# A change to a kernel

A Trainium2 kernel in raw Bass. Each change is traced through the code before it is run; then its result is given, and at the end why.

## The inputs

From the reference program:

~~~python
kernel_name = 'mk_decoder_postln_d1_seqx_r8_c2a7f1'
~~~

The reference program's inputs, by name, type and shape:

~~~text
x: float32 [16, 128, 128]
ctx_1024: float32 [16, 128, 128]
mask_1x1xSxS2_fk0: float32 [1, 1, 128, 128]
L0_attn_time_decay: float32 [128]
L0_attn_time_mix_k: float32 [1, 1, 128]
L0_attn_time_mix_v: float32 [1, 1, 128]
L0_attn_time_mix_r: float32 [1, 1, 128]
L0_attn_Wk: float32 [128, 128]
L0_attn_Wv: float32 [128, 128]
L0_attn_Wr: float32 [128, 128]
L0_attn_Wo: float32 [128, 128]
L0_attn_ln_g: float32 [128]
L0_attn_ln_b: float32 [128]
L0_xattn_Wq: float32 [128, 128]
L0_xattn_Wk: float32 [128, 128]
L0_xattn_Wv: float32 [128, 128]
L0_xattn_Wo: float32 [128, 128]
L0_xattn_bo: float32 [128]
L0_ffn_W_exp: float32 [128, 512]
L0_ffn_b_exp: float32 [512]
L0_ffn_up_weights: float32 [9, 256, 2, 2]
L0_ffn_up_bias: float32 [512]
L0_ffn_down_weights: float32 [9, 256, 2, 2]
L0_ffn_W_con: float32 [512, 128]
L0_ffn_b_con: float32 [128]
L0_ffn_down_bias: float32 [128]
~~~

## The kernel

This version passes the check below. Parts that the changes do not touch are left out, as marked.

~~~python
from contextlib import ExitStack
import concourse.bass as bass
from concourse import mybir
FP32 = mybir.dt.float32
BF16 = mybir.dt.bfloat16
ALU = mybir.AluOpType
ACT = mybir.ActivationFunctionType
AX = mybir.AxisListType
def decoder_program(nc, x, ctx_t, mask, mask_t, weights, columns, rows, w_exp_t, w_con,
                    up_local, down_local, up_cross, down_cross, out):
    P = 128
    B = x.shape[0]
    C = x.shape[2]
    T = x.shape[1]
    GB = 4
    G = B // GB
    GT = GB * T
    H = 16
    D = C // H
    HQ = 4
    NQ = H // HQ
    VW = D + 1
    STRIP = 32
    FB = w_exp_t.shape[1]
    LOCAL = 7
    EPS = 1e-5
    DEN_EPS = 1e-8
    MASKED = -1000000000.0
    QK_SCALE = float(D) ** -0.5
    PAIRS = [(0, 0), (0, 1), (0, 2), (1, 0), (1, 1), (2, 0)]
    RUNS = [[(n, p[0], 1) for n, p in enumerate(PAIRS)], [(0, 0, 3), (3, 0, 2), (5, 0, 1)]]
    SHIFT_ROW = len(PAIRS) * D
    NS = 3
    SK = 96
    C_DECAY, C_MIXK, C_MIXV, C_MIXR, C_G, C_B, C_UPB = range(7)
    W_K, W_V, W_R, W_O, X_Q, X_K, X_V, X_O = range(8)
    UP_AT = 3
    DOWN_AT = 8
    HIDDEN_AT = (11, 15)
    OUT_AT = (14, 18)
    ctx = ExitStack()
    with ctx:
        def sb(name, shape, dt=FP32):
            return ctx.enter_context(nc.sbuf_tensor(name, shape, dt))
        def sem(name):
            return ctx.enter_context(nc.semaphore(name))
        w_sb = sb("w_sb", [P, 8, C])
        col = sb("col", [P, columns.shape[1]])
        row = sb("row", [P, 3, C])
        row_ffn = sb("row_ffn", [P, C])
        ident = sb("ident", [P, P])
# ... lines 52 to 78 left out
        ekv, den, num, gated = early[:, 0, :], early[:, 1, :], early[:, 2, :], early[:, 3:5, :]
        zt = sb("zt", [P, 2, GT])
        part = [sb(f"part_{s}", [P, 2, 3, GT], BF16) for s in "qk"]
        rest = sb("rest", [P, 2, GT])
# ... lines 83 to 106 left out
        spill = [nc.dram_tensor(f"spill_{s}", [G, 3, P, GT], BF16, kind="Internal").ap() for s in "qk"]
        bank = [ctx.enter_context(nc.psum_tensor(f"bank{i}", [P, 512], FP32)) for i in range(8)]
# ... lines 109 to 115 left out
        const_ok = sem("const_ok")
        dve_const = sem("dve_const")
        decay_ok = sem("decay_ok")
        bias_ok = sem("bias_ok")
        dve_own = sem("dve_own")
        pool_own = sem("pool_own")
        stats_ok = sem("stats_ok")
        rstd_ok = sem("rstd_ok")
        z0_ok = sem("z0_ok")
        t0_ok = sem("t0_ok")
        xn_ok = sem("xn_ok")
        mixw_ok = sem("mixw_ok")
        proj_ok = sem("proj_ok")
        ek_ok = sem("ek_ok")
        er_raw = sem("er_raw")
        er_ok = sem("er_ok")
        ekv_ok = sem("ekv_ok")
        num_ok = sem("num_ok")
        gated_ok = sem("gated_ok")
        y_ok = sem("y_ok")
        res1_ok = sem("res1_ok")
        stats1_ok = sem("stats1_ok")
        rstd1_ok = sem("rstd1_ok")
        z1_ok = sem("z1_ok")
        xres1_ok = sem("xres1_ok")
        t1_ok = sem("t1_ok")
        zt1_ok = sem("zt1_ok")
        q_ok = sem("q_ok")
        q_first = sem("q_first")
        q_rest = sem("q_rest")
        q_second = sem("q_second")
        q_third = sem("q_third")
        kc_ok = sem("kc_ok")
        k_first = sem("k_first")
        k_rest = sem("k_rest")
        k_second = sem("k_second")
        k_third = sem("k_third")
        vc_ok = sem("vc_ok")
        v_ok = sem("v_ok")
        stack_in = [[sem(f"stack_{s}_in{i}") for i in range(2)] for s in "qk"]
        spilled = [[sem(f"spilled_{s}{g}") for g in range(G)] for s in "qk"]
# ... lines 157 to 202 left out
        def tok(g):
            return slice(g * GT, (g + 1) * GT)
        def grp(g):
            return slice(g * GB, (g + 1) * GB)
        def head_tok(s, b, h):
            g, t = divmod(b, GB)
            return stack[s][0:SK, g % 2, h, t * T:(t + 1) * T]
        def quads(ap):
            return ap.rearrange("p (h t) -> p h t", h=HQ)
        block = ctx.enter_context(nc.Block())
        @block.sync
        def _(sp):
            def load(dst, src, s):
                sp.dma_start(dst, src).then_inc(s, 16)
            x_tok = x.rearrange("b t c -> t b c")
            load(x_sb[:, grp(0), :], x_tok[:, grp(0), :], x_in[0])
            load(col[:], columns, col_in)
            load(w_sb[:], weights, w_in)
            load(ctx_sb[:, 0, :], ctx_t[:, tok(0)], ctx_in[0])
            load(x_sb[:, grp(1), :], x_tok[:, grp(1), :], x_in[1])
            load(mask_sb[:], mask, mask_in)
            load(mask_t_sb[:], mask_t, mask_in)
            load(ctx_sb[:, 1, :], ctx_t[:, tok(1)], ctx_in[1])
            for i in range(3):
                load(row[:, i, :], rows[i:i + 1, :].broadcast_to([P, C]), row_in)
            for g in range(2, G):
                load(x_sb[:, grp(g), :], x_tok[:, grp(g), :], x_in[g])
            load(wexp_sb[:], w_exp_t, ffn_in)
            load(wcon_sb[:], w_con, ffn_in)
# ... lines 232 to 235 left out
            def load_ctx(g):
                sp.wait_ge(kc_ok, g - 1)
                sp.wait_ge(vc_ok, g - 1)
                load(ctx_sb[:, g % 2, :], ctx_t[:, tok(g)], ctx_in[g])
            def spill_parts(s, g):
                sp.wait_ge([q_third, k_third][s], g + 1)
                sp.dma_start(spill[s][g].rearrange("n p t -> p n t"), part[s][:, g % 2, :, :]).then_inc(spilled[s][g], 16)
            def stack_rows(s, g):
# ... lines 244 to 254 left out
            def shift_rows(b):
                g, t = divmod(b, GB)
                sp.wait_ge(shiftt_sb, b + 1)
                for n in range(NS):
                    sp.dma_start(stack[0][SHIFT_ROW + n:SHIFT_ROW + n + 1, g % 2, :, t * T:(t + 1) * T],
                                 shift_t[n * H:(n + 1) * H, b % 2, :]).then_inc(shift_in[b % 2], 16)
            def pad_rows(s):
                sp.wait_ge(stack_filled[s], 1)
                sp.dma_start(stack[s][SHIFT_ROW:SK, 1, :, :], stack[s][SHIFT_ROW:SK, 0, :, :]).then_inc(pad_in[s], 16)
# ... lines 264 to 285 left out
            for g in range(G):
                sp.wait_ge(z3_ok, g + 1)
                sp.dma_start(out_tok[:, grp(g), :], z[:, grp(g), :]).then_inc(out_done, 16)
            sp.wait_ge(out_done, 16 * G)
        @block.gpsimd
        def _(pool):
            chain = [0]
            def link(ins):
                chain[0] += 1
                ins.then_inc(pool_own, 1)
                pool.wait_ge(pool_own, chain[0])
            nc.gpsimd.memset(ident[:], 0.0).then_inc(ident_0, 1)
            nc.gpsimd.memset(ident_bf[:], 0.0).then_inc(ident_0, 1)
            pool.wait_ge(ident_0, 2)
            for m in (ident, ident_bf):
                nc.gpsimd.affine_select(out=m[:], in_=m[:], compare_op=ALU.not_equal, fill=1.0, base=0,
# ... lines 302 to 304 left out
            nc.gpsimd.memset(one_col[:], 1.0).then_inc(const_ok, 1)
            pool.wait_ge(const_ok, 3)
            def rstd_of(k, bs, last):
                n = bs.stop - bs.start
                r, m = rstd[:, k, bs], nmr[:, k, bs]
                link(nc.gpsimd.tensor_scalar(r, mv[:, bs, 1], EPS, None, ALU.add))
                link(nc.gpsimd.tensor_tensor(r, r, neg_half[:, 0:n], ALU.pow))
                link(nc.gpsimd.tensor_tensor(m, mv[:, bs, 0], r, ALU.mult))
                nc.gpsimd.tensor_scalar(m, m, -1.0, 0.0, ALU.mult, ALU.add).then_inc(last, 1)
            def gate(g):
                pool.wait_ge(num_ok, g + 1)
                if g >= 2:
                    pool.wait_ge(y_ok, g - 1)
                nc.gpsimd.tensor_tensor(gated[:, g % 2, :], num, den, ALU.mult).then_inc(gated_ok, 1)
            def third_part(s, g, rest_s, second, third):
                pool.wait_ge(second, g + 1)
                nc.gpsimd.tensor_tensor(part[s][:, g % 2, 2, :], rest[:, s, :], part[s][:, g % 2, 1, :],
                                        ALU.subtract).then_inc(third, 1)
            def add_row(g, r, done):
                nc.gpsimd.tensor_tensor(xres[:, grp(g), :], z[:, grp(g), :],
                                        r.to_broadcast([P, GB, C]), ALU.add).then_inc(done, 1)
            def stack_fill(s, half):
                two_ones = 1.0 + 0x3F80 * 2.0 ** -23
                nc.gpsimd.memset(stack[s][0:SK, half, :, :].rearrange("p h t -> p (h t)").bitcast(FP32),
                                 two_ones if s == 1 else 0.0).then_inc(stack_filled[s], 1)
            def local_up():
                pool.wait_ge(ffn_in, 96)
                at = 0
                for k in range(LOCAL):
                    n = 2 ** k
                    w = local_w[:, 0, at:at + 2 * n * FB].rearrange("p (f o j) -> p f o j", f=FB, o=2)
                    dst = local_m[0][k % 2][:, 0:2 * n * FB].rearrange("p (f o j) -> p f o j", f=FB, o=2)
                    src = local_m[0][(k + 1) % 2][:, 0:n * FB].rearrange("p (f j) -> p f j", f=FB)
                    for o in range(2):
                        if k == 0:
                            ins = nc.gpsimd.tensor_copy(dst[:, :, o, :], w[:, :, o, :])
                        else:
                            ins = nc.gpsimd.tensor_tensor(dst[:, :, o, :], w[:, :, o, :], src, ALU.mult)
                        if k == LOCAL - 1:
                            ins.then_inc(local_ok, 1)
                        elif o == 1:
                            link(ins)
                        else:
                            link(ins)
                    at += 2 * n * FB
            def local_down():
                at = 0
                for k in range(LOCAL - 1, -1, -1):
                    n = 2 ** (LOCAL - 1 - k)
                    w = local_w[:, 1, at:at + 2 * n * FB].rearrange("p (f i) -> p f i", i=2)
                    dst = local_m[1][k % 2][:, 0:2 * n * FB].rearrange("p (f i) -> p f i", i=2)
                    src = local_m[1][(k + 1) % 2][:, 0:n * FB]
                    for i in range(2):
                        if k == LOCAL - 1:
                            ins = nc.gpsimd.tensor_copy(dst[:, :, i], w[:, :, i])
                        else:
                            ins = nc.gpsimd.tensor_tensor(dst[:, :, i], w[:, :, i], src, ALU.mult)
                        if k == 0:
                            ins.then_inc(local_ok, 1)
                        else:
                            link(ins)
                    at += 2 * n * FB
            stack_fill(1, 0)
            stack_fill(0, 0)
            for s in range(-1, G + 3):
                if 0 <= s - 2 < G:
                    pool.wait_ge(stats1_ok, s - 1)
                    rstd_of(1, grp(s - 2), rstd1_ok)
                if 0 <= s + 1 < G:
                    pool.wait_ge(stats_ok, s + 2)
                    rstd_of(0, grp(s + 1), rstd_ok)
                if 0 <= s - 1 < G:
                    third_part(1, s - 1, k_rest, k_second, k_third)
                    gate(s - 1)
                if 0 <= s - 3 < G:
                    third_part(0, s - 3, q_rest, q_second, q_third)
                if 0 <= s - 2 < G:
                    pool.wait_ge(z1_ok, GB * (s - 1))
                    if s == 2:
                        pool.wait_ge(row_in, 48)
                    add_row(s - 2, row[:, 0:1, :], xres1_ok)
            local_up()
            local_down()
            def cross(side, src, stage, dst, last):
                s = 2 ** stage
                n = src.shape[-1]
                other = hidden[:].rearrange("p f t -> p (f t)")[:, 0:FB * n].rearrange("p (f c) -> p f c", f=FB)
                for b in range(FB):
                    bit = (b >> stage) & 1
                    lo, hi = b & ~s, b | s
                    pair = (b >> 1) if stage == 0 else (b & 1)
                    c0 = 8 * stage + 4 * pair + (2 * bit if side == 0 else bit)
                    c1 = c0 + (1 if side == 0 else 2)
                    nc.gpsimd.tensor_scalar(dst[:, b, :], src[:, lo, :], cross_w[:, side, c0:c0 + 1], 0.0,
                                            ALU.mult, ALU.add).then_inc(pool_own, 1)
                    nc.gpsimd.tensor_scalar(other[:, b, :], src[:, hi, :], cross_w[:, side, c1:c1 + 1], 0.0,
                                            ALU.mult, ALU.add).then_inc(pool_own, 1)
                    chain[0] += 2
                pool.wait_ge(pool_own, chain[0])
                ins = nc.gpsimd.tensor_tensor(dst, dst, other, ALU.add)
                if last is not None:
                    ins.then_inc(last, 1)
                    pool.wait_ge(last, 1)
                else:
                    link(ins)
            pool.wait_ge(local_ok, 4)
            cross(1, wcon_sb, 1, down_cross_m[:, 0], None)
            cross(1, down_cross_m[:, 0], 0, down_cross_m[:, 1], downc_ok)
            pool.wait_ge(uplocal_sb, 2)
            cross(0, up_rows, 0, up_cross_m[:, 0], None)
            cross(0, up_cross_m[:, 0], 1, up_cross_m[:, 1], upc_ok)
            link(nc.gpsimd.tensor_tensor(row_ffn[:], row[:, 1, :], row[:, 2, :], ALU.add))
            for b in range(B):
                pool.wait_ge(stats2_ok, b + 1)
                rstd_of(2, slice(b, b + 1), rstd2_ok)
                if b % GB == GB - 1:
                    pool.wait_ge(z2_ok, b + 1)
                    add_row(b // GB, row_ffn[:, None, :], xres2_ok)
                if b in (10, 14):
                    pool.wait_ge(stats3_ok, (b - 10) // GB + 1)
                    rstd_of(3, grp((b - 10) // GB), rstd3_ok)
            for g in range(2, G):
                pool.wait_ge(stats3_ok, g + 1)
                rstd_of(3, grp(g), rstd3_ok)
        @block.vector
        def _(dve):
            chain = [0]
            def link(ins):
                chain[0] += 1
                ins.then_inc(dve_own, 1)
                dve.wait_ge(dve_own, chain[0])
            def norm_stats(src, bs, done):
                for b in range(bs.start, bs.stop):
                    ins = nc.vector.bn_stats(stats[:, b, :], src[:, b, :])
                    ins.then_inc(dve_own, 1)
                    chain[0] += 1
                dve.wait_ge(dve_own, chain[0])
                for b in range(bs.start, bs.stop):
                    ins = nc.vector.bn_aggr(mv[:, b, :], stats[:, b, :])
                    if b < bs.stop - 1:
                        ins.then_inc(dve_own, 1)
                        chain[0] += 1
                dve.wait_ge(dve_own, chain[0])
                ins.then_inc(done, 1)
            nc.vector.memset(v_sb[:, :, :, D:VW], 1.0).then_inc(dve_const, 1)
            nc.vector.memset(decay_row[:], 1.0).then_inc(dve_const, 1)
            dve.wait_ge(dve_const, 2)
            def scale_weights():
                dve.wait_ge(col_in, 16)
# ... lines 454 to 461 left out
                ins.then_inc(mixw_ok, 1)
            def wkv(g):
                e = g % 2
                if g == 0:
                    dve.wait_ge(decay_ok, 1)
                    link(nc.vector.tensor_scalar(decay_row[:], decay_row[:], decay[:, 0:1], None, ALU.mult))
                    link(nc.vector.memset(decay_row[:, :, 0:1], 0.0))
                dr = decay_row[:].rearrange("p b t -> p (b t)")
                dve.wait_ge(ek_ok, g + 1)
                dve.wait_ge(proj_ok, 3 * g + 2)
                if g >= 1:
                    dve.wait_ge(gated_ok, g)
                nc.vector.tensor_tensor(ekv, ek[:, e, :], bank[2][:], ALU.mult).then_inc(ekv_ok, 1)
                link(nc.vector.tensor_tensor_scan(den, dr, ek[:, e, :], 0.0, ALU.mult, ALU.add))
                dve.wait_ge(ekv_ok, g + 1)
                link(nc.vector.tensor_tensor_scan(num, dr, ekv, 0.0, ALU.mult, ALU.add))
                dve.wait_ge(er_ok, g + 1)
                link(nc.vector.scalar_tensor_tensor(den, den, DEN_EPS, er[:, e, :], ALU.add, ALU.mult))
                nc.vector.reciprocal(den, den).then_inc(num_ok, 1)
            def split(s, g, psum, scale, first, rest_s, third):
                p, r = part[s][:, g % 2], rest[:, s, :]
                dve.wait_ge(first, g + 1)
                if g >= 1:
                    dve.wait_ge(third, g)
                nc.vector.scalar_tensor_tensor(r, psum, scale, p[:, 0, :], ALU.mult,
                                               ALU.subtract).then_inc(rest_s, 1)
            def residual1(g):
                dve.wait_ge(y_ok, g + 1)
                nc.vector.tensor_tensor(x_sb[:, grp(g), :], x_sb[:, grp(g), :],
                                        bank[4][:].rearrange("p (b c) -> p b c", b=GB), ALU.add).then_inc(res1_ok, 1)
                dve.wait_ge(res1_ok, g + 1)
                norm_stats(x_sb, grp(g), stats1_ok)
            for s in range(-2, G + 3):
                if 0 <= s - 2 < G:
                    residual1(s - 2)
                if 0 <= s - 3 < G:
                    dve.wait_ge(q_ok, s - 2)
                    split(0, s - 3, bank[6][:], QK_SCALE, q_first, q_rest, q_third)
                if 0 <= s - 1 < G:
                    wkv(s - 1)
                if 0 <= s + 2 < G:
                    dve.wait_ge(x_in[s + 2], 16)
                    norm_stats(x_sb, grp(s + 2), stats_ok)
                if s == -2:
                    scale_weights()
                if 0 <= s < G:
                    dve.wait_ge(kc_ok, s + 1)
                    split(1, s, bank[7][:], 1.0, k_first, k_rest, k_third)
                if s == 0:
                    dve.wait_ge(mask_in, 32)
                    for m, b in ((mask_sb, bias_q), (mask_t_sb, bias_k)):
                        link(nc.vector.tensor_scalar(m[:], m[:], -1.0, 1.0, ALU.mult, ALU.add))
                        link(nc.vector.tensor_scalar(b[:], m[:], MASKED, None, ALU.mult))
                    link(nc.vector.tensor_reduce(bias_top[:], bias_q[:], AX.X, ALU.max))
                    nc.vector.tensor_scalar(bias_rel[:], bias_q[:], bias_top[:, 0:1], None,
                                            ALU.subtract).then_inc(bias_ok, 1)
            def quad_max(b, q):
                dve.wait_ge(s1_ok, NQ * b + q + 1)
                if q == 0 and b >= 2:
                    dve.wait_ge(shift_ok, b - 1)
                nc.vector.tensor_reduce(top[:, b % 2, q * HQ:(q + 1) * HQ], quads(bank[q % 2][:]), AX.X, ALU.max,
                                        negate=True).then_inc(max_ok, 1)
# ... lines 524 to 534 left out
            def add_bias(b, q):
                dve.wait_ge(s2_ok, NQ * b + q + 1)
                if q == 0 and b >= 2:
                    dve.wait_ge(av_ok, b - 1)
                nc.vector.tensor_tensor(probs[:, b % 2, q * HQ:(q + 1) * HQ, :], quads(bank[2 + q % 2][:]),
                                        bias_k[:, None, :].to_broadcast([P, HQ, T]), ALU.add).then_inc(added_ok, 1)
# ... lines 541 to 550 left out
            def residual2(b):
                dve.wait_ge(op_ok, b + 1)
                if b == 0:
                    dve.wait_ge(xres1_ok, G)
                nc.vector.tensor_tensor(x_sb[:, b, :], xres[:, b, :], bank[6][:, 0:C], ALU.add).then_inc(res2_ok, 1)
                dve.wait_ge(res2_ok, b + 1)
                norm_stats(x_sb, slice(b, b + 1), stats2_ok)
            def residual3(n):
                dve.wait_ge(f_ok, n + 1)
                dve.wait_ge(xres2_ok, n // 2 + 1)
                bs = slice(2 * n, 2 * n + 2)
                nc.vector.tensor_tensor(x_sb[:, bs, :], xres[:, bs, :],
                                        bank[5][:, 0:2 * C].rearrange("p (b c) -> p b c", b=2),
                                        ALU.add).then_inc(res3_ok, 1)
            def output_rows(g):
                dve.wait_ge(rstd3_ok, g + 1)
                for b in range(g * GB, (g + 1) * GB):
                    ins = nc.vector.tensor_scalar(z[:, b, :], x_sb[:, b, :], rstd[:, 3, b:b + 1], nmr[:, 3, b:b + 1],
                                                  ALU.mult, ALU.add)
                    if b < (g + 1) * GB - 1:
                        link(ins)
                ins.then_inc(z3_ok, 1)
            def ffn_stats(g):
                dve.wait_ge(res3_ok, 2 * (g + 1))
                norm_stats(x_sb, grp(g), stats3_ok)
            for s in range(B + 7):
                for q in range(NQ):
                    if s < B:
                        quad_max(s, q)
                    if 0 <= s - 2 < B:
                        add_bias(s - 2, q)
                    if q == 0 and 0 <= s - 5 < B:
                        residual2(s - 5)
                    if q == 1 and 0 <= s - 4 < B:
                        normalise(s - 4)
                    if q == 2 and s in (OUT_AT[0], OUT_AT[1]):
                        residual3(2 * OUT_AT.index(s))
                    if q == 0 and s - 1 in (OUT_AT[0], OUT_AT[1]):
                        residual3(2 * OUT_AT.index(s - 1) + 1)
                        ffn_stats(OUT_AT.index(s - 1))
                    if q == 3 and s - 2 in (OUT_AT[0], OUT_AT[1]):
                        output_rows(OUT_AT.index(s - 2))
                if s < B:
                    shift_parts(s)
                if s == DOWN_AT:
                    dve.wait_ge(upc_ok, 1)
                    nc.vector.tensor_tensor(up_b[:], up_cross_m[:, 1, :, C], col[:, C_UPB:C_UPB + FB],
                                            ALU.add).then_inc(upb_sb, 1)
                if s == B + 4:
                    residual3(4)
                if s == B + 5:
                    residual3(5)
                    ffn_stats(2)
            output_rows(2)
            residual3(6)
            residual3(7)
            ffn_stats(3)
            output_rows(3)
        @block.scalar
        def _(act):
            act.wait_ge(col_in, 16)
            nc.scalar.activation(decay[:], col[:, C_DECAY:C_DECAY + 1], ACT.Exp).then_inc(decay_ok, 1)
            def apply_norm(k, bs, ready, n, done):
                act.wait_ge(ready, n)
                for b in range(bs.start, bs.stop):
                    nc.scalar.activation(z[:, b, :], x_sb[:, b, :], ACT.Identity, bias=nmr[:, k, b:b + 1],
                                         scale=rstd[:, k, b:b + 1]).then_inc(done, 1)
            def second_part(s, g, rest_s, done):
                act.wait_ge(rest_s, g + 1)
                nc.scalar.activation(part[s][:, g % 2, 1, :], rest[:, s, :], ACT.Copy).then_inc(done, 1)
            for s in range(-1, G + 4):
                if 0 <= s < G:
                    act.wait_ge(t0_ok, s + 1)
                    if s == 0:
                        act.wait_ge(const_ok, 3)
                    if s >= 2:
                        act.wait_ge(proj_ok, 3 * (s - 1))
                    nc.scalar.activation(xn[:, s % 2, :, 1:T + 1], bank[0][:].rearrange("p (b t) -> p b t", b=GB),
                                         ACT.Identity, bias=col[:, C_B:C_B + 1],
                                         scale=col[:, C_G:C_G + 1]).then_inc(xn_ok, 1)
                    act.wait_ge(vc_ok, s + 1)
                    if s == 0:
                        act.wait_ge(dve_const, 2)
                    nc.scalar.activation(v_sb[:, grp(s), :, 0:D],
                                         bank[5][:].rearrange("p (b h d) -> p b h d", b=GB, h=H),
                                         ACT.Copy).then_inc(v_ok, 1)
                if 0 <= s - 2 < G:
                    apply_norm(1, grp(s - 2), rstd1_ok, s - 1, z1_ok)
                if 0 <= s - 1 < G:
                    second_part(1, s - 1, k_rest, k_second)
                if 0 <= s < G:
                    act.wait_ge(proj_ok, 3 * s + 1)
                    if s >= 2:
                        act.wait_ge(gated_ok, s - 1)
                    nc.scalar.activation(ek[:, s % 2, :], bank[1][:], ACT.Exp).then_inc(ek_ok, 1)
                    act.wait_ge(proj_ok, 3 * s + 3)
                    nc.scalar.activation(er[:, s % 2, :], bank[3][:], ACT.Exp, scale=-1.0).then_inc(er_raw, 1)
                if 0 <= s - 3 < G:
                    second_part(0, s - 3, q_rest, q_second)
                if 0 <= s < G:
                    act.wait_ge(er_raw, s + 1)
                    nc.scalar.activation(er[:, s % 2, :], er[:, s % 2, :], ACT.Identity,
                                         bias=one_col[:, 0:1]).then_inc(er_ok, 1)
                if 0 <= s + 1 < G:
                    apply_norm(0, grp(s + 1), rstd_ok, s + 2, z0_ok)
                if 0 <= s < G:
                    act.wait_ge(kc_ok, s + 1)
                    if s >= 2:
                        act.wait_ge(spilled[1][s - 2], 16)
                    nc.scalar.activation(part[1][:, s % 2, 0, :], bank[7][:], ACT.Copy).then_inc(k_first, 1)
                if 0 <= s - 2 < G:
                    g = s - 2
                    act.wait_ge(t1_ok, g + 1)
                    nc.scalar.activation(zt[:, g % 2, :], bank[5][:], ACT.Copy).then_inc(zt1_ok, 1)
                    act.wait_ge(q_ok, g + 1)
                    if g >= 2:
                        act.wait_ge(spilled[0][g - 2], 16)
                    nc.scalar.activation(part[0][:, g % 2, 0, :], bank[6][:], ACT.Copy,
                                         scale=QK_SCALE).then_inc(q_first, 1)
            def exps(b, q):
                act.wait_ge(added_ok, NQ * b + q + 1)
                p = probs[:, b % 2, q * HQ:(q + 1) * HQ, :]
                nc.scalar.activation(p, p, ACT.Exp).then_inc(exp_ok, 1)
            def shift_copy(b):
                act.wait_ge(shiftt_ok, b + 1)
                if b >= 2:
                    act.wait_ge(shift_in[b % 2], 48 * (b // 2))
                nc.scalar.activation(shift_t[:, b % 2, :], bank[7][0:NS * H, 0:T // 2].bitcast(BF16),
                                     ACT.Copy).then_inc(shiftt_sb, 1)
            def copy_out(ready, n, dst, src, done):
                act.wait_ge(ready, n)
                nc.scalar.activation(dst, src, ACT.Copy).then_inc(done, 1)
            def hidden_copy(g, f):
                act.wait_ge(h_ok, FB * g + f + 1)
                if f == 0:
                    act.wait_ge(upb_sb, 1)
                    if g >= 1:
                        act.wait_ge(f_ok, 2 * g)
                nc.scalar.activation(hidden[:, f, :], bank[5][:], ACT.Identity,
                                     bias=up_b[:, f:f + 1]).then_inc(h_sb, 1)
            for s in range(B + 7):
                for q in range(NQ):
                    if q == 0 and 0 <= s - 4 < B:
                        act.wait_ge(av_ok, s - 3)
                        if s - 4 >= 1:
                            act.wait_ge(ox_ok, s - 4)
                        nc.scalar.activation(o_t[:].rearrange("p g t -> p (g t)"), bank[4][:],
                                             ACT.Copy).then_inc(ot_ok, 1)
                    if q == 1 and 0 <= s - 1 < B:
                        shift_copy(s - 1)
                    if 0 <= s - 2 < B:
                        exps(s - 2, q)
                    if q == 1 and s == UP_AT:
                        act.wait_ge(y_ok, G)
                        copy_out(uplocal_ok, 1, up_rows[:, :, 0:C], bank[5][:].rearrange("p (f c) -> p f c", f=FB),
# ... lines 706 to 715 left out
                    if q == 2 and 0 <= s - 7 < B:
                        b = s - 7
                        if b >= 2 * GB:
                            act.wait_ge(h_ok, FB * (b // GB - 1))
                        copy_out(t2_ok, b + 1, zt[:, (b // GB) % 2, b % GB * T:(b % GB + 1) * T], bank[7][:, 0:T],
                                 zt2_ok)
                    if q == 3 and 0 <= s - 4 < B:
# ... lines 723 to 725 left out
                if 0 <= s - 6 < B:
                    apply_norm(2, slice(s - 6, s - 5), rstd2_ok, s - 5, z2_ok)
                for g in range(2):
                    if s == HIDDEN_AT[g] + 2:
                        act.wait_ge(h_sb, FB * (g + 1))
                        nc.scalar.activation(hidden[:], hidden[:], ACT.Gelu).then_inc(gelu_ok, FB)
                if s in (B + 3, B + 6):
                    g = 2 if s == B + 3 else 3
                    for f in range(FB):
                        act.wait_ge(h_ok, FB * g + f + 1)
                        if f == 0:
                            act.wait_ge(f_ok, 2 * g)
                        nc.scalar.activation(hidden[:, f, :], bank[f][:], ACT.Gelu,
                                             bias=up_b[:, f:f + 1]).then_inc(gelu_ok, 1)
        @block.tensor
        def _(pe):
            def mm(out_, lhs, rhs, start=True, stop=True, **kw):
                return nc.tensor.matmul(out_, lhs, rhs, start=start, stop=stop, **kw)
            def transposes(dst, g):
                for t in range(GB):
                    ins = nc.tensor.transpose(dst[:, t * T:(t + 1) * T], z[:, g * GB + t, :], ident[:])
                return ins
            def project_in(g):
                pe.wait_ge(z0_ok, GB * (g + 1))
                if g >= 1:
                    pe.wait_ge(xn_ok, g)
                transposes(bank[0], g).then_inc(t0_ok, 1)
                pe.wait_ge(ctx_in[g], 16)
                if g >= 1:
                    pe.wait_ge(v_ok, g)
                if g >= 3:
                    pe.wait_ge(zt1_ok, g - 2)
                for t in range(GB):
                    ins = mm(bank[5][:, t * C:(t + 1) * C], ctx_sb[:, g % 2, t * T:(t + 1) * T], w_sb[:, X_V, :])
                ins.then_inc(vc_ok, 1)
                pe.wait_ge(xn_ok, g + 1)
                pe.wait_ge(mixw_ok, 1)
                for n, (free, w) in enumerate(((ek_ok, W_K), (ekv_ok, W_V), (er_raw, W_R))):
                    if g >= 1:
                        pe.wait_ge(free, g)
                    dst = bank[1 + n][:].rearrange("p (b t) -> p b t", b=GB)
                    mm(dst, w_cur[:, w, :], xn[:, g % 2, :, 1:T + 1], stop=False)
                    mm(dst, w_last[:, w, :], xn[:, g % 2, :, 0:T], start=False).then_inc(proj_ok, 1)
                if g >= 1:
                    pe.wait_ge(k_rest, g)
                mm(bank[7][:], w_sb[:, X_K, :], ctx_sb[:, g % 2, :]).then_inc(kc_ok, 1)
            def project_out(g):
                pe.wait_ge(gated_ok, g + 1)
                if g >= 1:
                    pe.wait_ge(res1_ok, g)
                for t in range(GB):
                    ins = mm(bank[4][:, t * C:(t + 1) * C], gated[:, g % 2, t * T:(t + 1) * T], w_sb[:, W_O, :])
                ins.then_inc(y_ok, 1)
            def project_q(g):
                pe.wait_ge(z1_ok, GB * (g + 1))
                pe.wait_ge(v_ok, min(g + 3, G))
                if g >= 1:
                    pe.wait_ge(zt1_ok, g)
                transposes(bank[5], g).then_inc(t1_ok, 1)
                pe.wait_ge(zt1_ok, g + 1)
                if g >= 1:
                    pe.wait_ge(q_rest, g)
                mm(bank[6][:], w_sb[:, X_Q, :], zt[:, g % 2, :]).then_inc(q_ok, 1)
            up_l = local_m[0][(LOCAL - 1) % 2][:].rearrange("p (f j) -> p f j", f=FB)
            down_l = local_m[1][0][:].rearrange("p (f j) -> p f j", f=FB)
            pe.wait_ge(ident_ok, 2)
            pe.wait_ge(w_in, 16)
            for s in range(G + 2):
                if s < G:
                    project_in(s)
                if 0 <= s - 2 < G:
                    project_q(s - 2)
                if 0 <= s - 1 < G:
                    project_out(s - 1)
            def scores(b, q):
                g = b // GB
                if b % GB == 0 and q == 0:
                    for s in range(2):
                        pe.wait_ge(stack_in[s][g % 2], 16 * len(RUNS[s]) * (g // 2 + 1))
                        if g == 1:
                            pe.wait_ge(pad_in[s], 16)
                    if g >= 2:
                        pe.wait_ge(stack_zero[g % 2], 16 * (g // 2))
                if NQ * b + q >= 2:
                    pe.wait_ge(max_ok, NQ * b + q - 1)
                mm(quads(bank[q % 2][:]), ident_bf[:], bias_rel[:, None, :].to_broadcast([P, HQ, T]), stop=False,
                   skip_group_check=True)
                for j in range(HQ):
                    h = HQ * q + j
                    ins = mm(bank[q % 2][:, j * T:(j + 1) * T], head_tok(0, b, h), head_tok(1, b, h), start=False,
                             stop=(j == HQ - 1), skip_group_check=True)
                ins.then_inc(s1_ok, 1)
# ... lines 818 to 838 left out
            def hidden_part(g, f, dst):
                pe.wait_ge(zt2_ok, GB * (g + 1))
                mm(dst[:], up_m[:, f, :], zt[:, g % 2, :]).then_inc(h_ok, 1)
            def ffn_out(n):
                g = n // 2
                pe.wait_ge(gelu_ok, FB * (g + 1))
                if n >= 1:
                    pe.wait_ge(res3_ok, n)
                for t in range(2):
                    at = (n % 2 * 2 + t) * T
                    for f in range(FB):
                        ins = mm(bank[5][:, t * C:(t + 1) * C], hidden[:, f, at:at + T], down_m[:, f, :],
                                 start=(f == 0), stop=(f == FB - 1))
                ins.then_inc(f_ok, 1)
            def beside(s, q):
                if s == UP_AT and q == 1:
                    pe.wait_ge(local_ok, 4)
                    pe.wait_ge(zt1_ok, G)
                    pe.wait_ge(v_ok, G)
                    for f in range(FB):
                        ins = mm(bank[5][:, f * C:(f + 1) * C], up_l[:, f, :], wexp_sb[:, f, 0:C])
# ... lines 860 to 875 left out
                        ins = nc.tensor.transpose(bank[5][:, f * P:(f + 1) * P], up_cross_m[:, 1, f, 0:C], ident[:])
                    ins.then_inc(upt_ok, 1)
                for g in range(2):
                    if s - HIDDEN_AT[g] in (0, 1) and q % 2 == 1:
                        f = 2 * (s - HIDDEN_AT[g]) + q // 2
                        if f == 0 and g == 0:
                            pe.wait_ge(upm_ok, 1)
                        elif f == 0:
                            pe.wait_ge(res3_ok, 2 * g)
                        else:
                            pe.wait_ge(h_sb, FB * g + f)
                        hidden_part(g, f, bank[5])
                    if s == OUT_AT[g] and q % 2 == 1:
                        ffn_out(2 * g + q // 2)
            pe.wait_ge(bias_ok, 1)
            pe.wait_ge(dve_const, 2)
            pe.wait_ge(xn_ok, G)
            pe.wait_ge(ek_ok, G)
            pe.wait_ge(er_raw, G)
            pe.wait_ge(ekv_ok, G)
            for s in range(B + 7):
                for q in range(NQ):
                    if s < B:
                        scores(s, q)
                    if q == 0 and 0 <= s - 5 < B:
                        pe.wait_ge(ntsb_ok, s - 4)
                        pe.wait_ge(norm_ok, s - 4)
                        mm(bank[6][:, 0:C], o_norm_t[:], w_sb[:, X_O, :]).then_inc(op_ok, 1)
                    if q == 1 and 0 <= s - 4 < B:
                        pe.wait_ge(ot_ok, s - 3)
                        if s - 4 == 0:
                            pe.wait_ge(q_rest, G)
                        else:
                            pe.wait_ge(res2_ok, s - 4)
                        for n in range(NQ):
                            ins = nc.tensor.transpose(bank[6][:, n * T:(n + 1) * T], o_t[:, n, :], ident[:])
                        ins.then_inc(ox_ok, 1)
                    if q == 2 and 0 <= s - 7 < B:
                        pe.wait_ge(z2_ok, s - 6)
                        pe.wait_ge(shiftt_sb, min(s, B))
                        pe.wait_ge(ntsb_ok, min(s - 4, B))
                        nc.tensor.transpose(bank[7][:, 0:T], z[:, s - 7, :], ident[:]).then_inc(t2_ok, 1)
                    if 0 <= s - 2 < B:
                        scores_t(s - 2, q)
                    if q == 0 and 0 <= s - 1 < B:
                        pe.wait_ge(shift_ok, s)
                        if s == 1:
                            pe.wait_ge(k_rest, G)
                        if s - 5 >= 0:
                            pe.wait_ge(ntsb_ok, s - 4)
# ... lines 926 to 929 left out
                    if q == 3 and 0 <= s - 4 < B:
                        pe.wait_ge(norm_ok, s - 3)
                        pe.wait_ge(shiftt_sb, min(s, B))
                        if s - 7 >= 0:
                            pe.wait_ge(zt2_ok, s - 6)
# ... lines 935 to 939 left out
                    for f in range(FB):
                        if g == 2:
                            pe.wait_ge(max_ok, NQ * B)
                            pe.wait_ge(added_ok, NQ * B)
                        else:
                            pe.wait_ge(gelu_ok, FB * (g - 1) + f + 1)
                        hidden_part(g, f, bank[f])
                    if g == 3:
                        ffn_out(6)
                        ffn_out(7)
                if s == B + 4:
                    ffn_out(4)
                if s == B + 5:
                    ffn_out(5)
def kernel(**inputs):
    import numpy as np
    import concourse.bacc as bacc
    from concourse.bass_utils import run_bass_kernel_spmd
    def f(name):
        return np.asarray(inputs[name])
    P, FB, LOCAL = 128, 4, 7
    x = f("x")
    attn = {n: f("L0_attn_" + n) for n in ("time_decay", "time_mix_k", "time_mix_v", "time_mix_r",
                                           "Wk", "Wv", "Wr", "Wo", "ln_g", "ln_b")}
    def by_dim(w):
        return w.reshape(P, 16, 8).transpose(0, 2, 1).reshape(P, P)
    weights = np.stack([attn["Wk"].T, attn["Wv"].T, attn["Wr"].T, attn["Wo"].T,
                        by_dim(f("L0_xattn_Wq")), by_dim(f("L0_xattn_Wk")), f("L0_xattn_Wv"), f("L0_xattn_Wo")], axis=1)
    columns = np.concatenate(
        [attn[n].reshape(P, 1) for n in ("time_decay", "time_mix_k", "time_mix_v", "time_mix_r", "ln_g", "ln_b")]
        + [f("L0_ffn_up_bias").reshape(FB, P).T], axis=1)
    rows = np.stack([f("L0_xattn_bo"), f("L0_ffn_b_con"), f("L0_ffn_down_bias")])
    w_exp_t = np.concatenate([f("L0_ffn_W_exp").T.reshape(FB, P, P), f("L0_ffn_b_exp").reshape(FB, P, 1)],
                             axis=2).transpose(1, 0, 2)
    w_con = f("L0_ffn_W_con").reshape(FB, P, P).transpose(1, 0, 2)
    def up_local(w):
        p, blk = np.arange(P)[:, None, None, None], np.arange(FB)[None, :, None, None]
        parts = []
        for k in range(LOCAL):
            bit, low = np.arange(2)[None, None, :, None], np.arange(2 ** k)[None, None, None, :]
            pair = ((blk * P + p) >> (k + 1) << k) + low
            parts.append(w[k][pair, bit, (p >> k) & 1].reshape(P, -1))
        return np.concatenate(parts, axis=1)
    def down_local(w):
        p, blk = np.arange(P)[:, None, None, None], np.arange(FB)[None, :, None, None]
        parts = []
        for k in range(LOCAL - 1, -1, -1):
            n = 2 ** (LOCAL - 1 - k)
            high, bit = np.arange(n)[None, None, :, None], np.arange(2)[None, None, None, :]
            pair = ((blk * n + high) << k) + (p & (2 ** k - 1))
            parts.append(w[k][pair, (p >> k) & 1, bit].reshape(P, -1))
        return np.concatenate(parts, axis=1)
    def cross(w):
        return np.stack([w[k].reshape(2, P, 2, 2).transpose(1, 0, 2, 3) for k in (LOCAL, LOCAL + 1)],
                        axis=1).reshape(P, 16)
    up, down = f("L0_ffn_up_weights"), f("L0_ffn_down_weights")
    mask = f("mask_1x1xSxS2_fk0")[0, 0]
    arrays = {
        "x": x, "ctx_t": f("ctx_1024").transpose(2, 0, 1).reshape(P, -1), "mask": mask, "mask_t": mask.T,
        "weights": weights, "columns": columns, "rows": rows, "w_exp_t": w_exp_t, "w_con": w_con,
        "up_local": up_local(up), "down_local": down_local(down), "up_cross": cross(up), "down_cross": cross(down),
    }
    nc = bacc.Bacc("TRN2", target_bir_lowering=False, num_devices=1)
    given, args = {}, []
    for name, a in arrays.items():
        a = np.ascontiguousarray(a)
        given[f"in_{name}"] = a
        args.append(nc.dram_tensor(f"in_{name}", a.shape, mybir.dt.from_np(a.dtype), kind="ExternalInput").ap())
    args.append(nc.dram_tensor("out_y", x.shape, FP32, kind="ExternalOutput").ap())
    decoder_program(nc, *args)
    r = run_bass_kernel_spmd(nc, [given], core_ids=[0])
    return r.results[0]["out_y"]
~~~

## The check

Each version is built for the chip and then run in the instruction-level simulator with its race detector on. The run must end, and the outputs must be finite and agree with the reference within bounds. A version can fail by a data race, a semaphore race, a deadlock, NaN or inf, wrong values, a read of memory that it has not written, or a refusal by the build. The simulator fills memory that was never written with NaN and refuses most reads of bytes that still belong to an earlier tile.

## Change 1, to the kernel above

~~~diff
--- before.py
+++ after.py
@@ -364,25 +364,25 @@
                         else:
                             link(ins)
                     at += 2 * n * FB
-            stack_fill(1, 0)
-            stack_fill(0, 0)
-            for s in range(-1, G + 3):
-                if 0 <= s - 2 < G:
-                    pool.wait_ge(stats1_ok, s - 1)
-                    rstd_of(1, grp(s - 2), rstd1_ok)
+            for s in range(-1, G + 4):
                 if 0 <= s + 1 < G:
                     pool.wait_ge(stats_ok, s + 2)
                     rstd_of(0, grp(s + 1), rstd_ok)
                 if 0 <= s - 1 < G:
                     third_part(1, s - 1, k_rest, k_second, k_third)
                     gate(s - 1)
+                if 0 <= s - 2 < G:
+                    pool.wait_ge(stats1_ok, s - 1)
+                    rstd_of(1, grp(s - 2), rstd1_ok)
+                if 0 <= s - 4 < G:
+                    third_part(0, s - 4, q_rest, q_second, q_third)
+                if s in (0, 1):
+                    stack_fill(1 - s, 0)
                 if 0 <= s - 3 < G:
-                    third_part(0, s - 3, q_rest, q_second, q_third)
-                if 0 <= s - 2 < G:
-                    pool.wait_ge(z1_ok, GB * (s - 1))
-                    if s == 2:
+                    pool.wait_ge(z1_ok, GB * (s - 2))
+                    if s == 3:
                         pool.wait_ge(row_in, 48)
-                    add_row(s - 2, row[:, 0:1, :], xres1_ok)
+                    add_row(s - 3, row[:, 0:1, :], xres1_ok)
             local_up()
             local_down()
             def cross(side, src, stage, dst, last):
@@ -491,14 +491,14 @@
                                         bank[4][:].rearrange("p (b c) -> p b c", b=GB), ALU.add).then_inc(res1_ok, 1)
                 dve.wait_ge(res1_ok, g + 1)
                 norm_stats(x_sb, grp(g), stats1_ok)
-            for s in range(-2, G + 3):
+            def mixing_step(s):
+                if 0 <= s - 1 < G:
+                    wkv(s - 1)
                 if 0 <= s - 2 < G:
                     residual1(s - 2)
-                if 0 <= s - 3 < G:
-                    dve.wait_ge(q_ok, s - 2)
-                    split(0, s - 3, bank[6][:], QK_SCALE, q_first, q_rest, q_third)
-                if 0 <= s - 1 < G:
-                    wkv(s - 1)
+                if 0 <= s - 4 < G:
+                    dve.wait_ge(q_ok, s - 3)
+                    split(0, s - 4, bank[6][:], QK_SCALE, q_first, q_rest, q_third)
                 if 0 <= s + 2 < G:
                     dve.wait_ge(x_in[s + 2], 16)
                     norm_stats(x_sb, grp(s + 2), stats_ok)
@@ -573,7 +573,7 @@
             def ffn_stats(g):
                 dve.wait_ge(res3_ok, 2 * (g + 1))
                 norm_stats(x_sb, grp(g), stats3_ok)
-            for s in range(B + 7):
+            def attention_step(s):
                 for q in range(NQ):
                     if s < B:
                         quad_max(s, q)
@@ -601,6 +601,12 @@
                 if s == B + 5:
                     residual3(5)
                     ffn_stats(2)
+            for s in range(-2, G + 2):
+                mixing_step(s)
+            for s in range(B + 7):
+                attention_step(s)
+                if s < 2:
+                    mixing_step(G + 2 + s)
             output_rows(2)
             residual3(6)
             residual3(7)
@@ -618,7 +624,7 @@
             def second_part(s, g, rest_s, done):
                 act.wait_ge(rest_s, g + 1)
                 nc.scalar.activation(part[s][:, g % 2, 1, :], rest[:, s, :], ACT.Copy).then_inc(done, 1)
-            for s in range(-1, G + 4):
+            def mixing_step(s):
                 if 0 <= s < G:
                     act.wait_ge(t0_ok, s + 1)
                     if s == 0:
@@ -628,14 +634,17 @@
                     nc.scalar.activation(xn[:, s % 2, :, 1:T + 1], bank[0][:].rearrange("p (b t) -> p b t", b=GB),
                                          ACT.Identity, bias=col[:, C_B:C_B + 1],
                                          scale=col[:, C_G:C_G + 1]).then_inc(xn_ok, 1)
+                if 0 <= s - 3 < G:
+                    apply_norm(1, grp(s - 3), rstd1_ok, s - 2, z1_ok)
+                if 0 <= s < G:
                     act.wait_ge(vc_ok, s + 1)
                     if s == 0:
                         act.wait_ge(dve_const, 2)
                     nc.scalar.activation(v_sb[:, grp(s), :, 0:D],
                                          bank[5][:].rearrange("p (b h d) -> p b h d", b=GB, h=H),
                                          ACT.Copy).then_inc(v_ok, 1)
-                if 0 <= s - 2 < G:
-                    apply_norm(1, grp(s - 2), rstd1_ok, s - 1, z1_ok)
+                if 0 <= s + 1 < G:
+                    apply_norm(0, grp(s + 1), rstd_ok, s + 2, z0_ok)
                 if 0 <= s - 1 < G:
                     second_part(1, s - 1, k_rest, k_second)
                 if 0 <= s < G:
@@ -646,22 +655,20 @@
                     act.wait_ge(proj_ok, 3 * s + 3)
                     nc.scalar.activation(er[:, s % 2, :], bank[3][:], ACT.Exp, scale=-1.0).then_inc(er_raw, 1)
                 if 0 <= s - 3 < G:
-                    second_part(0, s - 3, q_rest, q_second)
+                    act.wait_ge(t1_ok, s - 2)
+                    nc.scalar.activation(zt[:, (s - 3) % 2, :], bank[5][:], ACT.Copy).then_inc(zt1_ok, 1)
                 if 0 <= s < G:
                     act.wait_ge(er_raw, s + 1)
                     nc.scalar.activation(er[:, s % 2, :], er[:, s % 2, :], ACT.Identity,
                                          bias=one_col[:, 0:1]).then_inc(er_ok, 1)
-                if 0 <= s + 1 < G:
-                    apply_norm(0, grp(s + 1), rstd_ok, s + 2, z0_ok)
-                if 0 <= s < G:
                     act.wait_ge(kc_ok, s + 1)
                     if s >= 2:
                         act.wait_ge(spilled[1][s - 2], 16)
                     nc.scalar.activation(part[1][:, s % 2, 0, :], bank[7][:], ACT.Copy).then_inc(k_first, 1)
-                if 0 <= s - 2 < G:
-                    g = s - 2
-                    act.wait_ge(t1_ok, g + 1)
-                    nc.scalar.activation(zt[:, g % 2, :], bank[5][:], ACT.Copy).then_inc(zt1_ok, 1)
+                if 0 <= s - 4 < G:
+                    second_part(0, s - 4, q_rest, q_second)
+                if 0 <= s - 3 < G:
+                    g = s - 3
                     act.wait_ge(q_ok, g + 1)
                     if g >= 2:
                         act.wait_ge(spilled[0][g - 2], 16)
@@ -688,7 +695,7 @@
                         act.wait_ge(f_ok, 2 * g)
                 nc.scalar.activation(hidden[:, f, :], bank[5][:], ACT.Identity,
                                      bias=up_b[:, f:f + 1]).then_inc(h_sb, 1)
-            for s in range(B + 7):
+            def attention_step(s):
                 for q in range(NQ):
                     if q == 0 and 0 <= s - 4 < B:
                         act.wait_ge(av_ok, s - 3)
@@ -737,6 +744,12 @@
                             act.wait_ge(f_ok, 2 * g)
                         nc.scalar.activation(hidden[:, f, :], bank[f][:], ACT.Gelu,
                                              bias=up_b[:, f:f + 1]).then_inc(gelu_ok, 1)
+            for s in range(-1, G + 2):
+                mixing_step(s)
+            for s in range(B + 7):
+                attention_step(s)
+                if s < 2:
+                    mixing_step(G + 2 + s)
         @block.tensor
         def _(pe):
             def mm(out_, lhs, rhs, start=True, stop=True, **kw):
@@ -753,8 +766,8 @@
                 pe.wait_ge(ctx_in[g], 16)
                 if g >= 1:
                     pe.wait_ge(v_ok, g)
-                if g >= 3:
-                    pe.wait_ge(zt1_ok, g - 2)
+                if g >= 4:
+                    pe.wait_ge(zt1_ok, g - 3)
                 for t in range(GB):
                     ins = mm(bank[5][:, t * C:(t + 1) * C], ctx_sb[:, g % 2, t * T:(t + 1) * T], w_sb[:, X_V, :])
                 ins.then_inc(vc_ok, 1)
@@ -766,6 +779,7 @@
                     dst = bank[1 + n][:].rearrange("p (b t) -> p b t", b=GB)
                     mm(dst, w_cur[:, w, :], xn[:, g % 2, :, 1:T + 1], stop=False)
                     mm(dst, w_last[:, w, :], xn[:, g % 2, :, 0:T], start=False).then_inc(proj_ok, 1)
+            def keys(g):
                 if g >= 1:
                     pe.wait_ge(k_rest, g)
                 mm(bank[7][:], w_sb[:, X_K, :], ctx_sb[:, g % 2, :]).then_inc(kc_ok, 1)
@@ -776,12 +790,13 @@
                 for t in range(GB):
                     ins = mm(bank[4][:, t * C:(t + 1) * C], gated[:, g % 2, t * T:(t + 1) * T], w_sb[:, W_O, :])
                 ins.then_inc(y_ok, 1)
-            def project_q(g):
+            def turn_queries(g):
                 pe.wait_ge(z1_ok, GB * (g + 1))
-                pe.wait_ge(v_ok, min(g + 3, G))
+                pe.wait_ge(v_ok, min(g + 4, G))
                 if g >= 1:
                     pe.wait_ge(zt1_ok, g)
                 transposes(bank[5], g).then_inc(t1_ok, 1)
+            def project_q(g):
                 pe.wait_ge(zt1_ok, g + 1)
                 if g >= 1:
                     pe.wait_ge(q_rest, g)
@@ -790,11 +805,15 @@
             down_l = local_m[1][0][:].rearrange("p (f j) -> p f j", f=FB)
             pe.wait_ge(ident_ok, 2)
             pe.wait_ge(w_in, 16)
-            for s in range(G + 2):
-                if s < G:
+            def mixing_step(s):
+                if 0 <= s < G:
                     project_in(s)
-                if 0 <= s - 2 < G:
-                    project_q(s - 2)
+                if 0 <= s - 3 < G:
+                    turn_queries(s - 3)
+                if 0 <= s < G:
+                    keys(s)
+                if 0 <= s - 3 < G:
+                    project_q(s - 3)
                 if 0 <= s - 1 < G:
                     project_out(s - 1)
             def scores(b, q):
@@ -887,13 +906,7 @@
                         hidden_part(g, f, bank[5])
                     if s == OUT_AT[g] and q % 2 == 1:
                         ffn_out(2 * g + q // 2)
-            pe.wait_ge(bias_ok, 1)
-            pe.wait_ge(dve_const, 2)
-            pe.wait_ge(xn_ok, G)
-            pe.wait_ge(ek_ok, G)
-            pe.wait_ge(er_raw, G)
-            pe.wait_ge(ekv_ok, G)
-            for s in range(B + 7):
+            def attention_step(s):
                 for q in range(NQ):
                     if s < B:
                         scores(s, q)
@@ -951,6 +964,18 @@
                     ffn_out(4)
                 if s == B + 5:
                     ffn_out(5)
+            for s in range(G + 2):
+                mixing_step(s)
+            pe.wait_ge(bias_ok, 1)
+            pe.wait_ge(dve_const, 2)
+            pe.wait_ge(xn_ok, G)
+            pe.wait_ge(ek_ok, G)
+            pe.wait_ge(er_raw, G)
+            pe.wait_ge(ekv_ok, G)
+            for s in range(B + 7):
+                attention_step(s)
+                if s < 2:
+                    mixing_step(G + 2 + s)
 def kernel(**inputs):
     import numpy as np
     import concourse.bacc as bacc
~~~

### Trace

1. Hunks in order.
   - Pool loop: runs to `G + 4`. `rstd_of(1, …)` follows `gate`, `third_part(0, …)` moves from s-3 to s-4, `add_row` from s-2 to s-3, and `stack_fill` into trips s = 0 and 1.
   - Vector: `mixing_step` runs `wkv` first, and the query `split` is at s-4. `attention_step` becomes a function; mixing steps 6 and 7 follow attention steps 0 and 1.
   - Scalar: `apply_norm(1, …)` moves to s-3, `apply_norm(0, …)` runs earlier, the `zt` copy and query first part are at s-3, and the second part at s-4. Same interleave.
   - Tensor: `project_in` loses `keys`. `project_q` splits into `turn_queries` and `project_q` at s-3, the `v_ok` threshold becomes `min(g + 4, G)`, and the `zt1_ok` wait moves to g >= 4. Same interleave.

2. Sizes. `residual3(7)` covers batches 14 and 15, so B = 16 and G = 4. Full-bank writes give GT = 512. No buffer grows.

3. Bank 5: can a value matmul overwrite queries not yet copied? The new guard `if g >= 4` never fires at G = 4. The last value write is `project_in(3)`; `turn_queries(0)` comes later in that step and waits `v_ok` 4. Every value copy is therefore finished before the first query transpose, and later transposes wait `zt1_ok >= g`. The relaxed guard is consistent.

4. Step 3 for a cycle. Tensor `turn_queries(0)` needs `z1_ok` 4 and `v_ok` 4. Scalar at s = 3 does the `xn` copy (`t0_ok` 4), `apply_norm(1, grp(0))` (`rstd1_ok` 1), then the value copy. `rstd1_ok` 1 comes from Pool s = 2, fed by `residual1(0)` on Vector s = 2. `project_in(3)` needs `ekv_ok` 3 from `wkv(2)`, first in Vector s = 3, which needs `gated_ok` 2 (Pool s = 2), `ek_ok` 3 and `er_ok` 3 (Scalar s = 2). Scalar then waits `t1_ok` 1, `kc_ok` 4 and `q_ok` 1; Tensor issues `turn_queries(0)`, `keys(3)` (`k_rest` 3, from Vector s = 2), `project_q(0)` in that order. No cycle.

5. Step 4. Vector: `wkv(3)` (`gated_ok` 3, Pool s = 3), `residual1(2)` (`y_ok` 3, Tensor s = 3), `split(0, 0)` (`q_ok` 1, `q_first` 1). Scalar: `second_part(1, 3)`, `zt` for group 1 on `t1_ok` 2, `second_part(0, 0)` on `q_rest` 1, then `q_ok` 2. Tensor `project_q(1)` waits `zt1_ok` 2 and `q_rest` 1, both produced earlier. Pool `third_part(0, 0)` waits `q_second` 1. This closes too.

6. Does attention step 0 need anything mixing step 6 produces? Tensor `scores(0, q)` waits `stack_in[0][0]` >= 48 and `stack_in[1][0]` >= 32: group 0 only. Query group 0 is finished by Pool at s = 4. Step 0 also needs `max_ok`, given by Vector after mixing step 5, whose waits (`y_ok` 4, `q_ok` 2, `q_first` 2, `q_third` 1) precede attention. Scalar's printed branches do nothing at s = 0.

7. Mixing step 6. Scalar `apply_norm(1, grp(3))` waits `rstd1_ok` 4 (Pool s = 5). Tensor `turn_queries(3)` waits `z1_ok` 16; `project_q(3)` waits `zt1_ok` 4 and `q_rest` 3. The latter is Vector `split(0, 2)` in its step 6, needing `q_first` 3 and `q_third` 2, both from steps 5. Step 7 holds `split(0, 3)`, `second_part(0, 3)`, `third_part(0, 3)`; attention step 1 before it needs `shift_ok` 1, `shiftt_ok` 1 and `k_rest` 4, none of them from step 7. `local_up` follows, and Tensor asks for `local_ok` only at s = 3.

8. Sync queue order. `load_ctx(3)` must in the old code precede the query-0 spill, because old Scalar step 3 waited `vc_ok` 4 before `second_part(0, 0)`. What still matters is whether `spill_parts(0, 2)` or `(0, 3)` stands ahead of `stack_rows(0, 0)`: that would hang, since group 2's `split` now follows attention step 0. The queue's main order and `stack_rows` are left out. The printed per-group helpers do not show such an order; no fault can be rested on it.

9. `stack_fill` later. `1 - s` gives stack 1 at s = 0, stack 0 at s = 1. `pad_rows` waits `stack_filled[s]` 1. Before stack 0's fill, Pool needs `k_second` 1 and `num_ok` 1, neither depending on a pad or stack row. `stack_rows` is partly hidden, but the semaphore and the bytes written are the same ones.

10. `part`, `rest`, `zt` reuse. The query first part for group g waits `spilled[0][g - 2]`; `second_part` of the same group follows it. `split` waits the third of g-1 before rewriting `rest`. The `zt` half for group g was last read by `project_q(g - 2)`, whose `q_ok` Scalar has already waited. Bank 6 is rewritten after `q_rest` g, and `split` itself waited `q_first`, so both readers are covered.

11. Do attention banks meet unfinished mixing? Banks 0 to 3 are covered before attention by `xn_ok`, `ek_ok`, `er_raw` and `ekv_ok` at G. Bank 7 at s = 1 waits `k_rest` 4. Bank 5 at s = 3 waits `zt1_ok` 4, bank 6 at s = 4 waits `q_rest` 4. Bank 4's last mixing reader is `residual1(3)`; Tensor's `z1_ok` 16 in step 6 lies downstream of it through `stats1_ok` and `rstd1_ok`. The Trainium skill's PSUM page says a bank and quadrant collision is not arbitrated, so these waits are needed, and they are present.

12. `z` and `x_sb`. `apply_norm(1, …)` rewrites `z` after Scalar waited `t0_ok` for that group. `add_row` waits `z1_ok`, with `s == 3` matching its first trip and `row_in` 48. `residual2(0)` waits `xres1_ok` 4, placing the later `apply_norm(2, …)` after Pool's reads; Tensor's `z` reads end before Scalar's `t1_ok` 4 wait.

13. Scalar's earlier `apply_norm(0, …)` writes the next group's `z` after `rstd_ok`. The `er` in-place pass keeps `er_raw`. The increments of each data semaphore keep their engine and group order, so no wait on one can be met by a different producer.

14. Weighing: no printed fault. The riskiest new arrangement is attention step 0 standing ahead of query group 3; the line that closes it is the `stack_in[s][g % 2]` wait, which at group 0 asks for group 0 alone. The residual risk is a hang from the unseen Sync order. The forecast is a pass.

Verdict before the run: it passes the check (chance of passing: 80 in 100).

### Result

The version passed the check.

## Why change 1 passed

A near version deadlocked:

~~~text
DeadlockException: Deadlock detected!
simulate(): machine quiescent with 42 timeline(s) still parked — deadlock:
  core 0 I-1597: parked on SemWait { wait: SyncWait { sync_type: semaphore, id: 125, ant_name: Some("rstd_ok"), wait_mode: sem_ge_imm, wait_value: Some(3), wait_reg: None }, receive_overhead_ns: 8 }
  core 0 I-2137: parked on SemWait { wait: SyncWait { sync_type: semaphore, id: 136, ant_name: Some("gated_ok"), wait_mode: sem_ge_imm, wait_value: Some(1), wait_reg: None }, receive_overhead_ns: 29 }
[cut]
~~~

From that version to this one:

~~~diff
--- before.py
+++ after.py
@@ -366,10 +366,10 @@
                     at += 2 * n * FB
             for s in range(-1, G + 4):
+                if 0 <= s + 1 < G:
+                    pool.wait_ge(stats_ok, s + 2)
+                    rstd_of(0, grp(s + 1), rstd_ok)
                 if 0 <= s - 1 < G:
                     third_part(1, s - 1, k_rest, k_second, k_third)
                     gate(s - 1)
-                if 0 <= s + 1 < G:
-                    pool.wait_ge(stats_ok, s + 2)
-                    rstd_of(0, grp(s + 1), rstd_ok)
                 if 0 <= s - 2 < G:
                     pool.wait_ge(stats1_ok, s - 1)
~~~

The change moves Scalar's `apply_norm(0, grp(s + 1), rstd_ok, s + 2, z0_ok)` ahead of `second_part(1, s - 1, k_rest, k_second)`. At s = 1 Scalar therefore waits for `rstd_ok` 3 before it can give `k_second` 1.

Pool at s = 1 waits for that `k_second` 1 in `third_part(1, 0, …)`. The passing version first runs `pool.wait_ge(stats_ok, s + 2)` and `rstd_of(0, grp(s + 1), rstd_ok)`. Vector gives `stats_ok` 3 at s = 0, in `norm_stats(x_sb, grp(2), …)`, without needing `k_second`, so Scalar is released.

The near version put `third_part` and `gate` first. Pool then waits for `k_second` 1, while Scalar waits for Pool's `rstd_ok` 3. The first message line, `rstd_ok` at 3, is exactly Scalar's wait at s = 1.

The `gated_ok` 1 wait follows: `gate(0)` stands behind the blocked `third_part`. It is likely Tensor's `project_out(0)`, since Vector stops earlier at `k_first` 2 in `split(1, 1, …)`.

The deciding rule comes from the code: each engine issues its waits in program order, so two queues may not each hold the increment that the other waits for behind a wait for the other's increment. In the kernel before the change, Scalar ran `second_part` before `apply_norm(0, …)`, and Pool already had `rstd_of(0, …)` ahead of `third_part`.

The trace in hindsight. The forecast was right, but the trace never tested the decisive cycle. Steps 4 and 5 begin at s = 3, when `apply_norm(0, …)` no longer runs; step 13 notes only that it comes "after `rstd_ok`". The pairing of `rstd_ok` 3 with `k_second` 1 at s = 1 is absent.

Step 6 is false: "`stack_in[0][0]` >= 48 and `stack_in[1][0]` >= 32". `RUNS[0]` has six entries and `RUNS[1]` three, so the thresholds are 96 and 48. Its conclusion about group 0 stands.

Step 8 left the Sync order open because those lines are left out; the passing run settles that it does not hang in the simulator. Step 9 rested partly on the hidden `stack_rows`. The chip was not run.

To carry over. When a wait is moved ahead of an increment on one engine, take the first trip where both occur and check that the engine supplying the wait does not itself first wait for that increment; here `rstd_ok` 3 against `k_second` 1 at s = 1.
